# A change to a kernel

A Trainium2 kernel in Tile for eight cores. Each change is traced through the code before it is run; then its result is given, and at the end why.

## The inputs

From the reference program:

~~~python
kernel_name = 'mk_adaln_d1_jaxref_r8_e7967e'
~~~

The reference program's inputs, by name, type and shape, before any split over the cores:

~~~text
L0_attn_x: bfloat16 [4, 512, 256]
L0_attn_W_K: bfloat16 [16, 128, 256]
L0_attn_W_Q: bfloat16 [16, 128, 256]
L0_attn_W_V: bfloat16 [16, 128, 256]
L0_attn_W_O: bfloat16 [256, 2048]
L0_ffn_down_w: bfloat16 [256, 128]
L0_ffn_down_b: bfloat16 [128]
L0_ffn_up_w: bfloat16 [128, 256]
L0_ffn_up_b: bfloat16 [256]
L0_ffn_router_w: bfloat16 [256, 8]
L0_ffn_router_b: bfloat16 [8]
L0_ffn_shared_w1: bfloat16 [128, 128]
L0_ffn_shared_b1: bfloat16 [128]
L0_ffn_shared_w2: bfloat16 [128, 128]
L0_ffn_shared_b2: bfloat16 [128]
L0_ffn_core_w: bfloat16 [256, 256]
L0_ffn_core_b: bfloat16 [256]
L0_ffn_e0_w1: bfloat16 [128, 128]
L0_ffn_e0_b1: bfloat16 [128]
L0_ffn_e0_w2: bfloat16 [128, 128]
L0_ffn_e0_b2: bfloat16 [128]
L0_ffn_e1_w1: bfloat16 [128, 256]
L0_ffn_e1_b1: bfloat16 [256]
L0_ffn_e1_w2: bfloat16 [256, 128]
L0_ffn_e1_b2: bfloat16 [128]
L0_ffn_e2_w1: bfloat16 [128, 384]
L0_ffn_e2_b1: bfloat16 [384]
L0_ffn_e2_w2: bfloat16 [384, 128]
L0_ffn_e2_b2: bfloat16 [128]
L0_ffn_e3_w1: bfloat16 [128, 512]
L0_ffn_e3_b1: bfloat16 [512]
L0_ffn_e3_w2: bfloat16 [512, 128]
L0_ffn_e3_b2: bfloat16 [128]
L0_ffn_e4_w1: bfloat16 [128, 128]
L0_ffn_e4_b1: bfloat16 [128]
L0_ffn_e4_w2: bfloat16 [128, 128]
L0_ffn_e4_b2: bfloat16 [128]
L0_ffn_e5_w1: bfloat16 [128, 256]
L0_ffn_e5_b1: bfloat16 [256]
L0_ffn_e5_w2: bfloat16 [256, 128]
L0_ffn_e5_b2: bfloat16 [128]
L0_ffn_e6_w1: bfloat16 [128, 384]
L0_ffn_e6_b1: bfloat16 [384]
L0_ffn_e6_w2: bfloat16 [384, 128]
L0_ffn_e6_b2: bfloat16 [128]
L0_ffn_e7_w1: bfloat16 [128, 512]
L0_ffn_e7_b1: bfloat16 [512]
L0_ffn_e7_w2: bfloat16 [512, 128]
L0_ffn_e7_b2: bfloat16 [128]
L0_c: bfloat16 [4, 256]
L0_wmod: bfloat16 [256, 1536]
~~~

## The kernel

This version passes the check below.

~~~python
import math
from contextlib import ExitStack
import concourse.bass as bass
from concourse import mybir
from concourse.kernels.custom_comms.operand import DstId, remote_transfer
from concourse.libnrt import (
    PhysicalAddress,
    get_dma_mask_from_physical,
    logical_to_physical_core_id,
)
BF = mybir.dt.bfloat16
F32 = mybir.dt.float32
F16 = mybir.dt.float16
ACTF = mybir.ActivationFunctionType
ALU = mybir.AluOpType
POOL = mybir.EngineType.Pool
GUARD_ENGINES = mybir.ALL_ENGINES
LIMIT = 2048
WARM = 7
FILL = 3
HID = [128, 256, 384, 512, 128, 256, 384, 512]
COST_LAMBDA = 1e-07
NH = 8
SCALE = 1.0 / math.sqrt(128.0)
LN_EPS = 1e-05
def input_shard_spec():
    ab = ("core_a", "core_b")
    return {
        "L0_attn_x": (ab, None, None),
        "L0_c": (ab, None),
        "L0_attn_W_Q": ("hbm", None, None),
        "L0_attn_W_K": ("hbm", None, None),
        "L0_attn_W_V": ("hbm", None, None),
        "L0_attn_W_O": (None, "hbm"),
    }
def _phys(arm, rank):
    base = arm.logical - arm.logical % 8
    return logical_to_physical_core_id(base + rank, arm.node_id_4, trn_type="TRN2")
def _transfer(arm, dst_rank, src, dst, sem):
    pd = _phys(arm, dst_rank)
    pa = PhysicalAddress.from_phys(pd)
    mask = get_dma_mask_from_physical(arm.pa.phys, pd)
    return bin(mask).count("1"), remote_transfer(
        dst_ids=[DstId(rid=pa.rid, pnc=pa.pnc)],
        dma_engine_mask=mask,
        remote_sem=sem.sem,
        src=src,
        dst=dst,
    )
def kernel(tc, ins, outs):
    nc = tc.nc
    out = outs[0]
    I = {k[3:]: v for k, v in ins.items()}
    with ExitStack() as es:
        sb = es.enter_context(tc.tile_pool(name="sb", bufs=1))
        wk = es.enter_context(tc.tile_pool(name="wk", bufs=2))
        wk4 = es.enter_context(tc.tile_pool(name="wk4", bufs=4))
        wk3 = es.enter_context(tc.tile_pool(name="wk3", bufs=3))
        psc = es.enter_context(tc.tile_pool(name="psc", bufs=4, space=bass.MemoryType.PSUM))
        psz = es.enter_context(tc.tile_pool(name="psz", bufs=2, space=bass.MemoryType.PSUM))
        psg = es.enter_context(tc.tile_pool(name="psg", bufs=2, space=bass.MemoryType.PSUM))
        def sc_tile(dt=F32):
            return psc.tile([128, 512 if dt == F32 else 1024], dt, tag="sc", name="sc")
        def z_tile(dt=F32):
            return psz.tile([128, 512], dt, tag="z", name="z")
        def g_tile(dt=F32):
            return psg.tile([128, 512 if dt == F32 else 1024], dt, tag="g", name="g")
        x_sb = sb.tile([128, 4, 256], BF, name="x_sb")
        E = mybir.EngineType
        xs = I["attn_x"][0].rearrange("(t p) d -> p t d", p=128)
        for t in (0, 2):
            nc.sync.dma_start(out=x_sb[:, t : t + 2], in_=xs[:, t : t + 2])
        cT = sb.tile([128, 2], BF, name="cT")
        wmod = sb.tile([128, 2, 1536], BF, name="wmod")
        wm = I["wmod"].rearrange("(k p) j -> p k j", p=128)
        for k in range(2):
            nc.scalar.dma_start(
                out=cT[:, k : k + 1], in_=I["c"][0:1, k * 128 : (k + 1) * 128].rearrange("o p -> p o")
            )
        nc.sync.dma_start(out=wmod[:, :, 0:512], in_=wm[:, :, 0:512])
        wT = {w: sb.tile([128, 2, NH, 128], BF, name=f"wT{w}") for w in "QKV"}
        wOr = sb.tile([128, NH, 256], BF, name="wOr")
        for w in "QKV":
            if w == "V":
                nc.sync.dma_start(out=wmod[:, :, 512:1536], in_=wm[:, :, 512:1536])
            nc.sync.dma_start_transpose(
                out=wT[w][:].rearrange("p c h q -> p c (h q)"), in_=I[f"attn_W_{w}"].rearrange("h p d -> (h p) d")
            )
        nc.sync.dma_start_transpose(out=wOr[:], in_=I["attn_W_O"][:, :])
        recv = [sb.tile([128, 256], BF, name=f"recv{p}") for p in range(2)]
        gat = [sb.tile([128, 8, 256], BF, name=f"gat{p}") for p in range(2)]
        ident = sb.tile([128, 128], BF, name="ident")
        identh = sb.tile([128, 128], F16, name="identh")
        mhalf = sb.tile([128, 4], F32, name="mhalf")
        warm = sb.tile([128, 4], F32, name="warm")
        V = sb.tile([128, 4, NH, 132], BF, name="V")
        mv = sb.tile([128, 4, 2], F32, name="mv")
        rstd = sb.tile([128, 4], F32, name="rstd")
        hn = sb.tile([128, 4, 256], F16, name="hn")
        cf = sb.tile([128, 2], F32, name="cf")
        sc_f = sb.tile([128, 2], F32, name="sc_f")
        scb = sb.tile([128, 2], BF, name="scb")
        scbc = sb.tile([128, 2, 128], BF, name="scbc")
        def rstd_of(mv, n, dst):
            nc.vector.tensor_scalar(dst, mv, LN_EPS, None, ALU.add)
            nc.gpsimd.tensor_tensor(dst, dst, mhalf[:, 0:n], ALU.pow)
        brow = sb.tile([128, 128], BF, name="brow")
        onec = sb.tile([128, 1], F32, name="onec")
        NCH = 20
        off = [0, 1, 3, 6, 10, 11, 13, 16]
        sel = sb.tile([128, NCH + 1, 128], BF, name="sel")
        costv = sb.tile([128, 8], F32, name="costv")
        rbf = sb.tile([128, 8], F32, name="rbf")
        dTn = sb.tile([128, 128], BF, name="dTn")
        top2 = [sb.tile([128, 8], F32, name=f"top2_{p}") for p in range(2)]
        gates = [sb.tile([128, 128], F16, name=f"gate{p}") for p in range(2)]
        nmr = sb.tile([128, 4], F32, name="nmr")
        hT = sb.tile([128, 2, 512], F16, name="hT")
        mcol = sb.tile([128, 8], F32, name="mcol")
        wz = z_tile()
        def filler(n):
            for i in range(n):
                nc.tensor.matmul(
                    wz[:], lhsT=ident[:], rhs=gat[0][:, 0:2, :].rearrange("p a b -> p (a b)"), start=True, stop=True
                )
        def mod_cols(first, mp):
            for i in range(4):
                for k in range(2):
                    nc.tensor.matmul(
                        mp[:, i : i + 1],
                        lhsT=wmod[:, k, first + i * 128 : first + (i + 1) * 128],
                        rhs=scb[:, k : k + 1],
                        start=(k == 0),
                        stop=(k == 1),
                    )
        def mod_evac(dst, mp):
            nc.vector.tensor_copy(mcol[:, dst : dst + 2], mp[:, 0:2])
            nc.vector.tensor_scalar(mcol[:, dst + 2 : dst + 4], mp[:, 2:4], 1.0, None, ALU.add)
        with tc.manual_schedule(engines={E.DVE, E.Pool, E.Activation, E.PE}):
            nc.vector.memset(mhalf[:], -0.5)
            nc.vector.memset(brow[:], 0.0)
            nc.gpsimd.memset(ident[:], 1.0)
            nc.gpsimd.affine_select(
                out=ident[:], in_=ident[:], pattern=[[-1, 128]], compare_op=ALU.is_equal,
                fill=0.0, base=0, channel_multiplier=1,
            )
            nc.gpsimd.tensor_copy(identh[:], ident[:])
            nc.gpsimd.memset(V[:, :, :, 128:129], 1.0)
            nc.scalar.activation(warm[:], mhalf[:], ACTF.Exp)
            nc.vector.memset(gat[0][:], 0.0)
            nc.scalar.activation(cf[:], cT[:], ACTF.Exp, scale=-1.0)
            filler(WARM)
            side = [
                lambda: nc.vector.tensor_scalar(cf[:], cf[:], 1.0, None, ALU.add),
                lambda: nc.vector.reciprocal(cf[:], cf[:]),
                lambda: nc.vector.tensor_tensor(sc_f[:], cf[:], cT[:], ALU.mult),
                lambda: nc.vector.tensor_copy(scb[:], sc_f[:]),
            ]
            for t in range(4):
                st = wk.tile([128, 6], F32, tag="st", name="st")
                nc.vector.bn_stats(st[:], x_sb[:, t, :])
                nc.vector.bn_aggr(mv[:, t, :], st[:])
                if t % 2:
                    rstd_of(mv[:, t - 1 : t + 1, 1], 2, rstd[:, t - 1 : t + 1])
            tph = [g_tile(F16), g_tile(F16)]
            for t in range(4):
                if t == 0:
                    nc.vector.scalar_tensor_tensor(
                        nmr[:, 0:2], mv[:, 0:2, 0], -1.0, rstd[:, 0:2], ALU.mult, ALU.mult
                    )
                if t == 0:
                    side[0]()
                if t != 1:
                    nc.vector.tensor_scalar(
                        hn[:, t, :], x_sb[:, t, :], mv[:, t, 0:1], rstd[:, t : t + 1], ALU.subtract, ALU.mult
                    )
                    if t == 0:
                        for f in side[1:]:
                            f()
                else:
                    nc.scalar.activation(
                        hn[:, t, :], x_sb[:, t, :], ACTF.Identity, bias=nmr[:, t : t + 1], scale=rstd[:, t : t + 1]
                    )
                if t == 0:
                    mpz = z_tile()
                    mod_cols(0, mpz)
                    filler(FILL)
                for c in range(2):
                    nc.tensor.transpose(
                        tph[c][:, t * 128 : (t + 1) * 128], hn[:, t, c * 128 : (c + 1) * 128], identh[:]
                    )
            mod_evac(0, mpz)
            nc.vector.tensor_scalar(
                hT[:, 0, :], tph[0][:, 0:512], mcol[:, 2:3], mcol[:, 0:1], ALU.mult, ALU.add
            )
            nc.scalar.activation(
                hT[:, 1, :], tph[1][:, 0:512], ACTF.Identity, bias=mcol[:, 1:2], scale=mcol[:, 3:4]
            )
            nc.vector.tensor_copy(scbc[:], sc_f[:].unsqueeze(2).broadcast_to([128, 2, 128]))
            nc.gpsimd.memset(onec[:], 1.0)
            for e in range(4):
                nc.gpsimd.memset(costv[:, e::4], -COST_LAMBDA * 2.0 * 128 * HID[e])
            for z in (dTn, gates[0], gates[1]):
                nc.gpsimd.memset(z[:], 0.0)
            for z in top2:
                nc.gpsimd.memset(z[:], -3e38)
            nc.gpsimd.memset(sel[:], 1.0)
            nc.gpsimd.affine_select(
                out=sel[:], in_=sel[:], pattern=[[-1, NCH + 1], [0, 128]], compare_op=ALU.is_equal,
                fill=0.0, base=0, channel_multiplier=1,
            )
        down_w = sb.tile([128, 2, 128], BF, name="down_w")
        nc.sync.dma_start(out=down_w[:], in_=I["ffn_down_w"].rearrange("(c p) l -> p c l", p=128))
        rw = sb.tile([128, 2, 8], BF, name="rw")
        nc.sync.dma_start(out=rw[:], in_=I["ffn_router_w"].rearrange("(c p) l -> p c l", p=128))
        rb = sb.tile([128, 8], BF, name="rb")
        nc.sync.dma_start(
            out=rb[:], in_=I["ffn_router_b"].rearrange("(o e) -> o e", o=1).broadcast_to([128, 8])
        )
        b2 = sb.tile([8, 128], BF, name="b2")
        w1 = sb.tile([128, NCH + 1, 128], BF, name="w1")
        w2 = sb.tile([128, NCH + 1, 128], BF, name="w2")
        up_w = sb.tile([128, 256], BF, name="up_w")
        nc.sync.dma_start(out=up_w[:], in_=I["ffn_up_w"][:, :])
        core_w = sb.tile([128, 2, 256], BF, name="core_w")
        nc.sync.dma_start(out=core_w[:], in_=I["ffn_core_w"].rearrange("(c p) l -> p c l", p=128))
        obr = sb.tile([128, 2, 256], BF, name="obr")
        nc.sync.dma_start(out=obr[:, 0, :], in_=I["ffn_up_b"].rearrange("(o p) -> o p", o=1).broadcast_to([128, 256]))
        nc.sync.dma_start(out=obr[:, 1, :], in_=I["ffn_core_b"].rearrange("(o p) -> o p", o=1).broadcast_to([128, 256]))
        nc.sync.dma_start(out=w2[:, NCH, :], in_=I["ffn_shared_w2"][:, :])
        nc.sync.dma_start(out=w1[:, NCH, :], in_=I["ffn_shared_w1"][:, :])
        for e, h in enumerate(HID):
            o, n = off[e], h // 128
            nc.sync.dma_start(
                out=brow[o : o + n, :], in_=I[f"ffn_e{e}_b1"].rearrange("(n p) -> n p", p=128)
            )
            nc.sync.dma_start(
                out=w2[:, o : o + n, :], in_=I[f"ffn_e{e}_w2"].rearrange("(n q) l -> q n l", q=128)
            )
        for i, nm in enumerate(("shared_b1", "down_b", "shared_b2")):
            nc.sync.dma_start(
                out=brow[NCH + i : NCH + i + 1, :], in_=I[f"ffn_{nm}"].rearrange("(o p) -> o p", o=1)
            )
        for e, h in enumerate(HID):
            n = h // 128
            nc.sync.dma_start(out=b2[e : e + 1, :], in_=I[f"ffn_e{e}_b2"].rearrange("(o p) -> o p", o=1))
            nc.sync.dma_start(
                out=w1[:, off[e] : off[e] + n, :], in_=I[f"ffn_e{e}_w1"].rearrange("l (n q) -> l n q", q=128)
            )
        def vcopy(o, i):
            nc.vector.tensor_copy(o, i)
        def acopy(o, i):
            nc.scalar.copy(o, i)
        qkT = sb.tile([128, NH, 2, 512], BF, name="qkT")
        def pair(kind):
            return [sc_tile()[:], sc_tile()[:]] if kind == "sc" else [z_tile()[:], z_tile()[:]]
        def project_qk(h, kind):
            halves = pair(kind)
            for i, w in enumerate("QK"):
                for c in range(2):
                    nc.tensor.matmul(
                        halves[i], lhsT=wT[w][:, c, h, :], rhs=hT[:, c, :], start=(c == 0), stop=(c == 1)
                    )
                (acopy, vcopy)[i](qkT[:, h, i, :], halves[i])
        def project_v(t, kind):
            halves = pair(kind)
            for hg in range(2):
                for c in range(2):
                    nc.tensor.matmul(
                        halves[hg],
                        lhsT=hT[:, c, t * 128 : (t + 1) * 128],
                        rhs=wT["V"][:, c, hg * 4 : hg * 4 + 4, :],
                        start=(c == 0),
                        stop=(c == 1),
                    )
                (acopy, vcopy)[hg](
                    V[:, t, hg * 4 : hg * 4 + 4, 0:128], halves[hg].rearrange("p (b q) -> p b q", q=128)
                )
        def clamp_bc(first, name):
            gp = g_tile()
            for k in range(2):
                nc.tensor.matmul(
                    gp[:, 0:256], lhsT=scbc[:, k, :], rhs=wmod[:, k, first : first + 256],
                    start=(k == 0), stop=(k == 1),
                )
            gs = wk.tile([128, 256], F32, tag="gs", name="gs")
            sgn = wk.tile([128, 256], F32, tag="sgn", name="sgn")
            g = sb.tile([128, 256], F32, name=name)
            nc.scalar.copy(gs[:], gp[:, 0:256])
            nc.gpsimd.tensor_scalar(sgn[:], gs[:], 0.0, 2.0, ALU.is_ge, ALU.mult)
            nc.gpsimd.tensor_scalar(sgn[:], sgn[:], -1.0, None, ALU.add)
            nc.gpsimd.tensor_tensor(gs[:], sgn[:], gs[:], ALU.mult)
            nc.gpsimd.tensor_scalar(gs[:], gs[:], 0.25, None, ALU.max)
            nc.gpsimd.tensor_tensor(g[:], sgn[:], gs[:], ALU.mult)
            return g
        wOT = sb.tile([128, NH, 256], BF, name="wOT")
        def scale_wo(hg, ga):
            hs = slice(hg * 4, hg * 4 + 4)
            nc.vector.tensor_tensor(
                wOT[:, hs, :], wOr[:, hs, :], ga[:].unsqueeze(1).broadcast_to([128, 4, 256]), ALU.mult
            )
        upg = sb.tile([128, 256], BF, name="upg")
        coreg = sb.tile([128, 2, 256], BF, name="coreg")
        ob = sb.tile([128, 256], F32, name="ob")
        with tc.manual_schedule(engines={E.PE, E.Pool, E.DVE, E.Activation}):
            project_qk(0, "z")
            project_qk(1, "sc")
            project_qk(2, "sc")
            project_qk(3, "z")
            ga = clamp_bc(512, "ga")
            gb = clamp_bc(1280, "gb")
            project_qk(4, "sc")
            project_qk(5, "sc")
            project_qk(6, "z")
            project_qk(7, "sc")
            project_v(0, "sc")
            project_v(1, "z")
            mpz2 = g_tile()
            mod_cols(768, mpz2)
            mod_evac(4, mpz2)
            project_v(2, "sc")
            scale_wo(0, ga)
            project_v(3, "sc")
            nc.vector.memset(gat[1][:], 0.0)
        cc = es.enter_context(
            tc.collective(
                replica_groups=[list(range(8))],
                shared_outs=[recv[0][:], recv[1][:], gat[0][:], gat[1][:]],
                sems=4,
            )
        )
        R = [sb.tile([128, NH, 2], F32, name=f"R{p}") for p in range(2)]
        zT = [sb.tile([128, NH, 256], BF, name=f"zT{p}") for p in range(2)]
        ptile = {}
        znt = {}
        def scores(p, g):
            if p == 0:
                for h in (2 * g, 2 * g + 1):
                    s = sc_tile()
                    q = qkT[:, h, 0, :]
                    k = qkT[:, h, 1, :]
                    nc.tensor.matmul(s[:, 0:256], lhsT=k[:, 0:128], rhs=q[:, 0:256], start=True, stop=True)
                    nc.tensor.matmul(s[:, 256:384], lhsT=k[:, 128:256], rhs=q[:, 128:256], start=True, stop=True)
                    pT = wk4.tile([128, 3, 128], BF, tag="pT", name="pT")
                    nc.scalar.activation(pT[:].rearrange("p b q -> p (b q)"), s[:, 0:384], ACTF.Exp, scale=SCALE)
                    nc.gpsimd.affine_select(
                        out=pT[:, 0:3:2, :], in_=pT[:, 0:3:2, :], pattern=[[0, 2], [1, 128]],
                        compare_op=ALU.is_ge, fill=0.0, base=0, channel_multiplier=-1,
                    )
                    ptile[0, h] = pT
            else:
                q = qkT[:, g, 0, :]
                k = qkT[:, g, 1, :]
                s = sc_tile()
                s2 = sc_tile()
                nc.tensor.matmul(s[:, 0:256], lhsT=k[:, 256:384], rhs=q[:, 256:512], start=True, stop=True)
                nc.tensor.matmul(s[:, 256:384], lhsT=k[:, 384:512], rhs=q[:, 384:512], start=True, stop=True)
                for j in range(2):
                    nc.tensor.matmul(
                        s2[:, j * 256 : (j + 1) * 256], lhsT=k[:, j * 128 : (j + 1) * 128], rhs=q[:, 256:512],
                        start=True, stop=True,
                    )
                pT = wk3.tile([128, 7, 128], BF, tag="pTb", name="pTb")
                nc.scalar.activation(
                    pT[:, 0:3].rearrange("p b q -> p (b q)"), s[:, 0:384], ACTF.Exp, scale=SCALE
                )
                nc.gpsimd.affine_select(
                    out=pT[:, 0:3:2, :], in_=pT[:, 0:3:2, :], pattern=[[0, 2], [1, 128]],
                    compare_op=ALU.is_ge, fill=0.0, base=0, channel_multiplier=-1,
                )
                nc.scalar.activation(
                    pT[:, 3:7].rearrange("p b q -> p (b q)"), s2[:], ACTF.Exp, scale=SCALE
                )
                ptile[1, g] = pT
        BLK = ((((0, 0),), ((0, 1), (1, 2))), (((0, 3), (1, 5), (2, 0)), ((0, 4), (1, 6), (2, 1), (3, 2))))
        def attend(p, h):
            pT = ptile[p, h]
            z = z_tile()
            for t, blocks in enumerate(BLK[p]):
                for i, (j, b) in enumerate(blocks):
                    nc.tensor.matmul(
                        z[:, t * 129 : (t + 1) * 129], lhsT=pT[:, b, :], rhs=V[:, j, h, 0:129],
                        start=(i == 0), stop=(i == len(blocks) - 1),
                    )
            zv = z[:, 0:258].rearrange("p (t q) -> p t q", t=2)
            nc.vector.reciprocal(R[p][:, h, :], zv[:, :, 128])
            if h % 2 == 0:
                znt[p, h // 2] = wk3.tile([128, 2, 2, 128], BF, tag="zn", name="zn")
            nc.vector.tensor_tensor(
                znt[p, h // 2][:, h % 2], zv[:, :, 0:128],
                R[p][:, h, :].unsqueeze(2).broadcast_to([128, 2, 128]), ALU.mult,
            )
        def transpose_z(p, g, copy, tile=g_tile):
            tp = tile(BF)
            tv = tp[:, 0:512].rearrange("p (i t q) -> p i t q", i=2, t=2)
            for i in range(2):
                for t in range(2):
                    nc.tensor.transpose(tv[:, i, t, :], znt[p, g][:, i, t, :], ident[:])
            copy(zT[p][:, 2 * g : 2 * g + 2, :], tp[:, 0:512].rearrange("p (i q) -> p i q", i=2))
        x1 = [None, None]
        at = [sb.tile([128, 2, 256], BF, name=f"at{p}") for p in range(2)]
        def w_o_part(p, t, ps, heads):
            for h in heads:
                nc.tensor.matmul(
                    ps[:, 0:256], lhsT=zT[p][:, h, t * 128 : (t + 1) * 128], rhs=wOT[:, h, :],
                    start=(h == 0), stop=(h == NH - 1),
                )
        def w_o_copy(p, t, ps):
            (acopy, vcopy)[t](at[p][:, t, :], ps[:, 0:256])
        def exact_attention(p, ps):
            with tc.For_i(0, NH) as h:
                one = bass.ds(h, 1)
                for t in range(2):
                    nk = 2 * p + t + 1
                    s = z_tile()
                    n = nk * 128
                    nc.tensor.matmul(
                        s[:, 0:n], lhsT=qkT[:, one, 0, (nk - 1) * 128 : n].squeeze(1),
                        rhs=qkT[:, one, 1, 0:n].squeeze(1), start=True, stop=True,
                    )
                    sf = wk.tile([128, 512], F32, tag="fs", name="fs")
                    vcopy(sf[:, 0:n], s[:, 0:n])
                    nc.gpsimd.affine_select(
                        out=sf[:, n - 128 : n], in_=sf[:, n - 128 : n], pattern=[[-1, 128]],
                        compare_op=ALU.is_ge, fill=-1e30, base=0, channel_multiplier=1,
                    )
                    m = wk.tile([128, 2], F32, tag="fm", name="fm")
                    nc.vector.reduce_max(m[:, 0:1], sf[:, 0:n], axis=mybir.AxisListType.X)
                    nc.vector.tensor_scalar(sf[:, 0:n], sf[:, 0:n], m[:, 0:1], None, ALU.subtract)
                    nc.scalar.activation(sf[:, 0:n], sf[:, 0:n], ACTF.Exp, scale=SCALE)
                    nc.vector.reduce_sum(m[:, 1:2], sf[:, 0:n], axis=mybir.AxisListType.X)
                    nc.vector.reciprocal(m[:, 1:2], m[:, 1:2])
                    pn = wk.tile([128, 512], BF, tag="fp", name="fp")
                    nc.vector.tensor_scalar(pn[:, 0:n], sf[:, 0:n], m[:, 1:2], None, ALU.mult)
                    tp = psz.tile([128, 1024], BF, tag="z", name="zb")
                    for j in range(nk):
                        nc.tensor.transpose(tp[:, j * 128 : (j + 1) * 128], pn[:, j * 128 : (j + 1) * 128], ident[:])
                    pt = wk.tile([128, 512], BF, tag="ft", name="ft")
                    vcopy(pt[:, 0:n], tp[:, 0:n])
                    z = z_tile()
                    for j in range(nk):
                        nc.tensor.matmul(
                            z[:, 0:128], lhsT=V[:, j, one, 0:128].squeeze(1), rhs=pt[:, j * 128 : (j + 1) * 128],
                            start=(j == 0), stop=(j == nk - 1),
                        )
                    vcopy(zT[p][:, one, t * 128 : (t + 1) * 128].squeeze(1), z[:, 0:128])
            for t in range(2):
                w_o_part(p, t, ps[t], range(NH))
            if p == 1:
                nc.scalar.activation(warm[:], warm[:], ACTF.Gelu)
        okc = [None, None]
        ksum = [None, None]
        def check_1(p):
            a = wk.tile([128, 16], F32, tag="ka", name="ka")
            rv = R[p][:].rearrange("p h t -> p (h t)")
            nc.vector.tensor_scalar(a[:], rv, 2.0**-60, None, ALU.is_ge)
            ksum[p] = wk.tile([128, 1], F32, tag="kb", name="kb")
            nc.vector.scalar_tensor_tensor(a[:], rv, 2.0**60, a[:], ALU.is_le, ALU.mult, accum_out=ksum[p][:])
        def check_2(p):
            ps = z_tile()
            nc.tensor.matmul(ps[0:1, 0:1], lhsT=ksum[p][:], rhs=onec[:], start=True, stop=True)
            okc[p] = sb.tile([1, 1], mybir.dt.int32, name=f"ok{p}")
            vcopy(okc[p][:], ps[0:1, 0:1])
        def guard(p, ps):
            v = nc.values_load(okc[p][0:1, 0:1], engines=GUARD_ENGINES)
            with tc.If(v < LIMIT):
                exact_attention(p, ps)
        xa = [sb.tile([128, 256], F32, name=f"xa{p}") for p in range(2)]
        def send(p, half):
            for arm in tc.SwitchCoreId([POOL], n=256):
                me = arm.logical % 8
                oth = 1 - me % 2
                n, tr = _transfer(arm, me ^ 1, at[p][:, oth, :], recv[p][:], cc.sems[p])
                assert n == 16
                cc.remote_dma_fused([tr])
            nc.vector.tensor_tensor(
                xa[p][:], at[p][:, bass.ds(half, 1), :].squeeze(1),
                x_sb[:, bass.ds(half + 2 * p, 1), :].squeeze(1), ALU.add,
            )
        h2T = [sb.tile([128, 2, 128], F16, name=f"h2T{p}") for p in range(2)]
        def tiny(name, n=8, dt=F32):
            return wk.tile([128, n], dt, tag=name, name=name)
        def receive(p):
            cc.wait_inc(cc.sems[p], 16, acquire=[recv[p][:]])
            xf = sb.tile([128, 256], F32, name=f"x1_{p}")
            nc.vector.tensor_tensor(xf[:], xa[p][:], recv[p][:], ALU.add)
            x1[p] = xf
            st = tiny("st", 6)
            nc.vector.bn_stats(st[:], xf[:])
            mv2 = tiny("mv2", 2)
            nc.vector.bn_aggr(mv2[:], st[:])
            return mv2
        xo = [sb.tile([128, 256], F32, name=f"xo{p}") for p in range(2)]
        def add_bias(p):
            nc.gpsimd.tensor_tensor(xo[p][:], x1[p][:], ob[:], ALU.add)
        def receive_rs(mv2):
            rs = tiny("rs", 1)
            rstd_of(mv2[:, 1:2], 1, rs[:])
            return rs
        def receive_b(p, mv2, rs):
            xf = x1[p]
            h2n = tiny("h2n", 256, F16)
            nc.vector.tensor_scalar(h2n[:], xf[:], mv2[:, 0:1], rs[:], ALU.subtract, ALU.mult)
            return h2n
        def norm_t(p, h2n):
            tp = sc_tile(F16)
            for c in range(2):
                nc.tensor.transpose(tp[:, c * 128 : (c + 1) * 128], h2n[:, c * 128 : (c + 1) * 128], identh[:])
            return tp
        def norm_evac(p, tp, act):
            for c in range(2):
                src = tp[:, c * 128 : (c + 1) * 128]
                if c in act:
                    nc.scalar.activation(
                        h2T[p][:, c, :], src, ACTF.Identity, bias=mcol[:, 4 + c : 5 + c], scale=mcol[:, 6 + c : 7 + c]
                    )
                else:
                    nc.vector.tensor_scalar(
                        h2T[p][:, c, :], src, mcol[:, 6 + c : 7 + c], mcol[:, 4 + c : 5 + c], ALU.mult, ALU.add
                    )
        def route_mm(p):
            dn = sc_tile()
            lp = (z_tile, g_tile)[p]()
            for c in range(2):
                nc.tensor.matmul(lp[:, 0:8], lhsT=h2T[p][:, c, :], rhs=rw[:, c, :], start=(c == 0), stop=(c == 1))
                nc.tensor.matmul(dn[:, 0:128], lhsT=down_w[:, c, :], rhs=h2T[p][:, c, :], start=(c == 0), stop=(c == 1))
            return dn, lp
        def route_act(p, dn):
            gh = tiny("gh", 128, BF)
            nc.scalar.activation(gh[:], dn[:, 0:128], ACTF.Gelu, bias=bcol[:, NCH + 1 : NCH + 2])
            return gh
        def route_top(lp):
            lg = tiny("lg")
            nc.vector.tensor_tensor(lg[:], lp[:, 0:8], rbf[:], ALU.add)
            top = tiny("top")
            nc.vector.max(top[:], lg[:])
            dd = tiny("dd")
            nc.vector.tensor_scalar(dd[:], top[:], top[:, 0:1], None, ALU.subtract)
            return lg, top, dd
        def route_th(dd):
            th = tiny("th")
            nc.scalar.activation(th[:], dd[:], ACTF.Tanh, scale=0.5)
            return th
        def route_2(p, th, lg, top):
            t2 = top2[p]
            sg = tiny("sg")
            nc.gpsimd.tensor_scalar(sg[:], lg[:], top[:, 0:1], 2.0, ALU.is_ge, ALU.mult)
            den = tiny("den")
            nc.vector.tensor_scalar(den[:], th[:], -1.0, 1.0, ALU.mult, ALU.add)
            nc.vector.tensor_copy(t2[:, 0:2], top[:, 0:2])
            nc.vector.reciprocal(den[:], den[:])
            mr = tiny("mr")
            nc.vector.match_replace(mr[:], t2[:], lg[:], 3e38)
            ex = tiny("ex")
            ssum = tiny("ssum", 1)
            nc.vector.scalar_tensor_tensor(ex[:], th[:], 1.0, den[:], ALU.add, ALU.mult, accum_out=ssum[:])
            msk = tiny("msk")
            nc.vector.tensor_scalar(msk[:], mr[:], 3e38, 0.5, ALU.is_equal, ALU.mult)
            nc.vector.reciprocal(ssum[:], ssum[:])
            dp = tiny("dp", 1)
            nc.vector.scalar_tensor_tensor(dp[:], ex[:, 1:2], -1.0, ssum[:], ALU.add, ALU.mult)
            return dp, msk, sg
        def route_tq(dp):
            tq = tiny("tq", 1)
            nc.scalar.activation(tq[:], dp[:], ACTF.Tanh, scale=-0.5)
            return tq
        def route_3(p, tq, msk, sg):
            gt = tiny("gt")
            nc.vector.tensor_scalar(gt[:], sg[:], -1.0, tq[:], ALU.add, ALU.mult)
            nc.vector.scalar_tensor_tensor(gates[p][:, 0:8], gt[:], 1.0, msk[:], ALU.add, ALU.mult)
            g32 = None
            if p == 1:
                g32 = tiny("g32")
                nc.vector.scalar_tensor_tensor(g32[:], gt[:], 1.0, msk[:], ALU.add, ALU.mult)
            return gates[p], g32
        def hid_bias(c0):
            hp_ = sc_tile()
            nc.tensor.matmul(
                hp_[:], lhsT=brow[:], rhs=sel[:, c0 : c0 + 4, :], start=True, stop=False, skip_group_check=True
            )
            return hp_
        def hid_main(c0, hp_, gh):
            first = hp_ is None
            hp_ = sc_tile() if first else hp_
            for j in range(min(4, NCH + 1 - c0)):
                nc.tensor.matmul(
                    hp_[:, j * 128 : (j + 1) * 128], lhsT=w1[:, c0 + j, :], rhs=gh[:],
                    start=first, stop=True, skip_group_check=True,
                )
            return hp_
        def hid_act(c0, hp_, hid):
            nc.scalar.activation(
                hid[:, c0 : c0 + 4, :].rearrange("p a b -> p (a b)"), hp_[:], ACTF.Gelu
            )
        def hid_act_b(c0, hp_, hid):
            for j in range(min(4, NCH + 1 - c0)):
                nc.scalar.activation(
                    hid[:, c0 + j, :], hp_[:, j * 128 : (j + 1) * 128], ACTF.Gelu, bias=bcol[:, c0 + j : c0 + j + 1]
                )
        def y_mm(es, yp, hid):
            for k, e in enumerate(es):
                n = HID[e] // 128
                for j in range(n):
                    nc.tensor.matmul(
                        yp[:, k * 128 : (k + 1) * 128], lhsT=hid[:, off[e] + j, :],
                        rhs=w2[:, off[e] + j, :], start=(j == 0), stop=(j == n - 1),
                    )
            return yp
        def y_gate_act(es, yp, gy, g32):
            for k, e in enumerate(es):
                nc.scalar.activation(
                    gy[:, e, :], yp[:, k * 128 : (k + 1) * 128], ACTF.Copy, scale=g32[:, e : e + 1]
                )
        def y_gate(es, yp, gy, gate):
            n, e = len(es), es[0]
            nc.vector.tensor_tensor(
                gy[:, e : e + n, :], yp[:, 0 : n * 128].rearrange("p (e l) -> p e l", e=n),
                gate[:, e : e + n].unsqueeze(2).broadcast_to([128, n, 128]), ALU.mult,
            )
        def core_mm(gx):
            fo = sc_tile()
            for c in range(2):
                nc.tensor.matmul(fo[:, 0:256], lhsT=gx[:, c, :], rhs=coreg[:, c, :], start=(c == 0), stop=False)
            return fo
        def gate_t(gate):
            tp = g_tile(F16)
            nc.tensor.transpose(tp[:, 0:128], gate[:], identh[:])
            gT = wk.tile([128, 128], F16, tag="gT", name="gT")
            nc.vector.tensor_copy(gT[:], tp[:, 0:128])
            return gT
        def y_sum(tp, gy, gT, hid, es, first, last):
            for e in es:
                if e == 8:
                    nc.tensor.matmul(
                        tp[:, 0:128], lhsT=w2[:, NCH, :], rhs=hid[:, NCH, :], start=(e == first), stop=(e == last)
                    )
                elif e == 9:
                    nc.tensor.matmul(tp[:, 0:128], lhsT=negD[:], rhs=gT[:], start=(e == first), stop=(e == last))
                else:
                    nc.tensor.matmul(tp[:, 0:128], lhsT=gy[:, e, :], rhs=ident[:], start=(e == first), stop=(e == last))
        def y_evac(tp):
            yT = tiny("yT", 128, BF)
            nc.vector.tensor_scalar(yT[:], tp[:, 0:128], ct2[:], None, ALU.add)
            return yT
        def y_up(p, yT, fo):
            nc.tensor.matmul(fo[:, 0:256], lhsT=yT[:], rhs=upg[:], start=False, stop=True)
            res = sb.tile([128, 256], BF, name=f"res{p}")
            nc.vector.tensor_tensor(res[:], fo[:, 0:256], xo[p][:], ALU.add)
            return res
        def gather(p, res, queues):
            for arm in tc.SwitchCoreId([POOL], n=256):
                me = arm.logical % 8
                n, tr = _transfer(arm, 0, res[:], gat[p][:, me, :], cc.sems[2 + p])
                cc.remote_dma_fused([tr])
                if me == 0:
                    tot = sum(
                        bin(get_dma_mask_from_physical(_phys(arm, r), arm.pa.phys)).count("1") for r in range(8)
                    )
                    cc.wait_inc(cc.sems[2 + p], tot, acquire=[gat[p][:]])
            ov = out[:, :, :].rearrange("b (f h p) d -> p b f h d", f=2, h=2)
            for hh in range(2):
                queues[hh].dma_start(
                    out=ov[:, :, p, hh, :], in_=gat[p][:].rearrange("p (b h) d -> p b h d", h=2)[:, :, hh, :]
                )
        bcol = sb.tile([128, 40], F32, name="bcol")
        gb1 = sb.tile([128, NCH], BF, name="gb1")
        csum = sb.tile([128, 8], F32, name="csum")
        ct = sb.tile([128, 1], F32, name="ct")
        ct2 = sb.tile([128, 1], F32, name="ct2")
        negD = sb.tile([128, 128], BF, name="negD")
        def bias_cols():
            bp = g_tile(BF)
            nc.tensor.transpose(bp[:, 0:32], brow[0:32, :], ident[0:32, 0:32])
            nc.tensor.transpose(bp[:, 32:40], b2[:], ident[0:8, 0:8])
            nc.vector.tensor_copy(bcol[:], bp[:, 0:40])
        def const_mm():
            dps = g_tile()
            for e, h in enumerate(HID):
                n = h // 128
                for j in range(n):
                    nc.tensor.matmul(
                        dps[:, e : e + 1], lhsT=w2[:, off[e] + j, :], rhs=gb1[:, off[e] + j : off[e] + j + 1],
                        start=(j == 0), stop=(j == n - 1),
                    )
            dpsum.append(dps)
        dpsum = []
        def const_scale():
            dps = dpsum[0]
            nc.vector.tensor_scalar(dTn[:, 0:8], dps[:, 0:8], -1.0, None, ALU.mult)
            nc.vector.scalar_tensor_tensor(
                csum[:], dps[:, 0:8], 1.0, bcol[:, 32:40], ALU.mult, ALU.add, accum_out=ct[:]
            )
            nc.vector.scalar_tensor_tensor(ct2[:], bcol[:, NCH + 2 : NCH + 3], 0.1, ct[:], ALU.mult, ALU.add)
        def const_finish():
            dp2 = g_tile(BF)
            nc.tensor.transpose(dp2[:, 0:128], dTn[:], ident[:])
            nc.vector.tensor_copy(negD[:], dp2[:, 0:128])
        def scale_up():
            nc.gpsimd.tensor_tensor(upg[:], up_w[:], gb[:], ALU.mult)
        def scale_core(c):
            nc.gpsimd.tensor_tensor(coreg[:, c, :], core_w[:, c, :], gb[:], ALU.mult)
        def scale_bias():
            nc.gpsimd.tensor_tensor(ob[:], obr[:, 0, :], obr[:, 1, :], ALU.add)
            nc.gpsimd.tensor_tensor(ob[:], ob[:], gb[:], ALU.mult)
        def scale_shared():
            nc.gpsimd.tensor_scalar(w2[:, NCH, :], w2[:, NCH, :], 0.1, None, ALU.mult)
            nc.gpsimd.tensor_tensor(rbf[:], rb[:], costv[:], ALU.add)
        with tc.manual_schedule(engines={E.PE, E.Activation, E.DVE, E.Pool}):
            half = nc.vector.partition_id() % 2
            scores(0, 0)
            scores(0, 1)
            for g in range(4):
                attend(0, 2 * g)
                if g == 1:
                    scale_wo(1, ga)
                attend(0, 2 * g + 1)
                if g < 2:
                    scores(0, g + 2)
                else:
                    scores(1, g - 2)
                if g:
                    transpose_z(0, g - 1, vcopy)
            attend(1, 0)
            check_1(0)
            scores(1, 2)
            transpose_z(0, 3, vcopy)
            attend(1, 1)
            scores(1, 3)
            check_2(0)
            ps = [g_tile(), g_tile()]
            for t in range(2):
                w_o_part(0, t, ps[t], range(NH))
            guard(0, ps)
            w_o_copy(0, 0, ps[0])
            w_o_copy(0, 1, ps[1])
            send(0, half)
            attend(1, 2)
            scores(1, 4)
            transpose_z(1, 0, vcopy)
            attend(1, 3)
            scores(1, 5)
            scale_up()
            bias_cols()
            attend(1, 4)
            scores(1, 6)
            scale_core(0)
            transpose_z(1, 1, vcopy)
            n0 = receive(0)
            attend(1, 5)
            scores(1, 7)
            nc.scalar.activation(gb1[:], bcol[:, 0:NCH], ACTF.Gelu)
            rs0 = receive_rs(n0)
            scale_bias()
            scale_shared()
            scale_core(1)
            attend(1, 6)
            h2n = receive_b(0, n0, rs0)
            transpose_z(1, 2, acopy, sc_tile)
            attend(1, 7)
            ps = [g_tile(), g_tile()]
            for t in range(2):
                w_o_part(1, t, ps[t], range(0, 4))
            check_1(1)
            tp = norm_t(0, h2n)
            norm_evac(0, tp, (0, 1))
            transpose_z(1, 3, vcopy, sc_tile)
            check_2(1)
            for t in range(2):
                w_o_part(1, t, ps[t], range(4, 6))
            for t in range(2):
                w_o_part(1, t, ps[t], range(6, 8))
            guard(1, ps)
            w_o_copy(1, 0, ps[0])
            w_o_copy(1, 1, ps[1])
            send(1, half)
            dn, lp = route_mm(0)
            gh = route_act(0, dn)
            gx = wk.tile([128, 2, 128], BF, tag="gx", name="gx")
            nc.scalar.activation(gx[:], h2T[0][:], ACTF.Gelu)
            lg, top, dd = route_top(lp)
            add_bias(0)
            th = route_th(dd)
            n1 = receive(1)
            rs1 = receive_rs(n1)
            bs = [hid_bias(c0) for c0 in (0, 4, 8)]
            hid = wk.tile([128, NCH + 1, 128], BF, tag="hid", name="hid")
            gy = wk.tile([128, 9, 128], BF, tag="gy", name="gy")
            for c0, b in zip((0, 4, 8), bs):
                hid_main(c0, b, gh)
                hid_act(c0, b, hid)
            dp, msk, sg = route_2(0, th, lg, top)
            h2n = receive_b(1, n1, rs1)
            hid_act(12, hid_main(12, hid_bias(12), gh), hid)
            tq = route_tq(dp)
            hid_act(16, hid_main(16, hid_bias(16), gh), hid)
            hid_act_b(20, hid_main(20, None, gh), hid)
            lo, hi = (0, 1, 2, 3), (4, 5, 6, 7)
            ya = y_mm(lo, z_tile(), hid)
            const_mm()
            tp = norm_t(1, h2n)
            norm_evac(1, tp, ())
            yb = y_mm(hi, z_tile(), hid)
            gate, _ = route_3(0, tq, msk, sg)
            dn, lp = route_mm(1)
            gh = route_act(1, dn)
            lg, top, dd = route_top(lp)
            th = route_th(dd)
            add_bias(1)
            const_scale()
            y_gate(lo, ya, gy, gate)
            b = hid_bias(0)
            const_finish()
            hid1 = wk.tile([128, NCH + 1, 128], BF, tag="hid", name="hid")
            gy1 = wk.tile([128, 9, 128], BF, tag="gy", name="gy")
            hid_act(0, hid_main(0, b, gh), hid1)
            hid_act(4, hid_main(4, hid_bias(4), gh), hid1)
            gT = gate_t(gate)
            hid_act(8, hid_main(8, hid_bias(8), gh), hid1)
            dp, msk, sg = route_2(1, th, lg, top)
            ytp = g_tile()
            y_sum(ytp, gy, gT, hid, (8, 0, 1, 2, 3, 9), 8, 7)
            y_gate(hi, yb, gy, gate)
            hid_act(12, hid_main(12, hid_bias(12), gh), hid1)
            tq = route_tq(dp)
            hid_act_b(20, hid_main(20, None, gh), hid1)
            hid_act(16, hid_main(16, hid_bias(16), gh), hid1)
            y_sum(ytp, gy, gT, hid, hi, 8, 7)
            gate, g32 = route_3(1, tq, msk, sg)
            yT = y_evac(ytp)
            fo = core_mm(gx)
            ya = y_mm(lo, z_tile(), hid1)
            res = y_up(0, yT, fo)
            gather(0, res, (nc.sync, nc.sync))
            y_gate(lo, ya, gy1, gate)
            gT = gate_t(gate)
            yb = y_mm(hi[:3], z_tile(), hid1)
            gx1 = wk.tile([128, 2, 128], BF, tag="gx", name="gx")
            nc.scalar.activation(gx1[:], h2T[1][:], ACTF.Gelu)
            y_gate_act(hi[:3], yb, gy1, g32)
            yc = y_mm(hi[3:], sc_tile(), hid1)
            y_gate(hi[3:], yc, gy1, gate)
            ytp = g_tile()
            y_sum(ytp, gy1, gT, hid1, (8, 0, 1, 2, 3), 8, 6)
            fo = core_mm(gx1)
            y_sum(ytp, gy1, gT, hid1, (9, 7, 4, 5, 6), 8, 6)
            yT = y_evac(ytp)
            res = y_up(1, yT, fo)
            gather(1, res, (nc.sync, nc.scalar))
~~~

## The check

Each version is built for the chip and then run in the instruction-level simulator with its race detector on. The run must end, and the outputs must be finite and agree with the reference within bounds. A version can fail by a data race, a semaphore race, a deadlock, NaN or inf, wrong values, a read of memory that it has not written, or a refusal by the build. The simulator fills memory that was never written with NaN and refuses most reads of bytes that still belong to an earlier tile. Tile gives a tile its slot at its first write; tiles of one tag take their slots in the order in which the code first writes them, while other ready work may be reordered; a deadlock over slots is found when the kernel is built. The race detector takes semaphore waits and drains, with what follows from them, as order. Queue order serves between TensorE's matmuls and transposes, except in the row-tile case below; on another engine it does not order a compute instruction's write after an earlier compute instruction's read, whatever the distance. It also counts as data races, when nothing orders them, two engines on one PSUM bank and 32-partition quadrant, reads included; two matmuls from different row tiles of one tiling mode into one bank and quadrant; and two Pool instructions in which different Q7 cores both read or both write the same 16 partitions, the cores being counted from each operand's start partition. A wait on an engine's compute instruction covers its earlier compute instructions. Most reads of SBUF or PSUM bytes last written under another tensor's name are refused, padding included.

## Change 1, to the kernel above

~~~diff
--- before.py
+++ after.py
@@ -16,8 +16,7 @@
 POOL = mybir.EngineType.Pool
 GUARD_ENGINES = mybir.ALL_ENGINES
 LIMIT = 2048
-WARM = 7
-FILL = 3
+WARM = 10
 HID = [128, 256, 384, 512, 128, 256, 384, 512]
 COST_LAMBDA = 1e-07
 NH = 8
@@ -77,12 +76,12 @@
             nc.scalar.dma_start(
                 out=cT[:, k : k + 1], in_=I["c"][0:1, k * 128 : (k + 1) * 128].rearrange("o p -> p o")
             )
-        nc.sync.dma_start(out=wmod[:, :, 0:512], in_=wm[:, :, 0:512])
+        nc.sync.dma_start(out=wmod[:, :, 0:768], in_=wm[:, :, 0:768])
         wT = {w: sb.tile([128, 2, NH, 128], BF, name=f"wT{w}") for w in "QKV"}
         wOr = sb.tile([128, NH, 256], BF, name="wOr")
         for w in "QKV":
             if w == "V":
-                nc.sync.dma_start(out=wmod[:, :, 512:1536], in_=wm[:, :, 512:1536])
+                nc.sync.dma_start(out=wmod[:, :, 768:1536], in_=wm[:, :, 768:1536])
             nc.sync.dma_start_transpose(
                 out=wT[w][:].rearrange("p c h q -> p c (h q)"), in_=I[f"attn_W_{w}"].rearrange("h p d -> (h p) d")
             )
@@ -133,6 +132,26 @@
                         start=(k == 0),
                         stop=(k == 1),
                     )
+        def clamp_mm(first, tile=z_tile):
+            gp = tile()
+            for k in range(2):
+                nc.tensor.matmul(
+                    gp[:, 0:256], lhsT=scbc[:, k, :], rhs=wmod[:, k, first : first + 256],
+                    start=(k == 0), stop=(k == 1),
+                )
+            return gp
+        def clamp_g():
+            return clamp_mm(1280, g_tile)
+        def clamp_ops(gp, eng, name):
+            gs = wk.tile([128, 256], F32, tag="gs", name="gs")
+            sgn = wk.tile([128, 256], F32, tag="sgn", name="sgn")
+            g = sb.tile([128, 256], F32, name=name)
+            nc.scalar.activation(gs[:], gp[:, 0:256], ACTF.Copy, scale=2.0)
+            return g, [
+                lambda: eng.tensor_scalar(sgn[:], gs[:], 0.0, 0.5, ALU.is_ge, ALU.subtract),
+                lambda: eng.tensor_scalar(gs[:], gs[:], 0.0, 0.5, ALU.abs_max, ALU.max),
+                lambda: eng.tensor_tensor(g[:], sgn[:], gs[:], ALU.mult),
+            ]
         def mod_evac(dst, mp):
             nc.vector.tensor_copy(mcol[:, dst : dst + 2], mp[:, 0:2])
             nc.vector.tensor_scalar(mcol[:, dst + 2 : dst + 4], mp[:, 2:4], 1.0, None, ALU.add)
@@ -181,14 +200,15 @@
                     nc.scalar.activation(
                         hn[:, t, :], x_sb[:, t, :], ACTF.Identity, bias=nmr[:, t : t + 1], scale=rstd[:, t : t + 1]
                     )
+                    nc.scalar.copy(scbc[:], sc_f[:].unsqueeze(2).broadcast_to([128, 2, 128]))
                 if t == 0:
                     mpz = z_tile()
                     mod_cols(0, mpz)
-                    filler(FILL)
                 for c in range(2):
                     nc.tensor.transpose(
                         tph[c][:, t * 128 : (t + 1) * 128], hn[:, t, c * 128 : (c + 1) * 128], identh[:]
                     )
+            gaps = clamp_mm(512)
             mod_evac(0, mpz)
             nc.vector.tensor_scalar(
                 hT[:, 0, :], tph[0][:, 0:512], mcol[:, 2:3], mcol[:, 0:1], ALU.mult, ALU.add
@@ -196,7 +216,7 @@
             nc.scalar.activation(
                 hT[:, 1, :], tph[1][:, 0:512], ACTF.Identity, bias=mcol[:, 1:2], scale=mcol[:, 3:4]
             )
-            nc.vector.tensor_copy(scbc[:], sc_f[:].unsqueeze(2).broadcast_to([128, 2, 128]))
+            ga, ops = clamp_ops(gaps, nc.vector, "ga")
             nc.gpsimd.memset(onec[:], 1.0)
             for e in range(4):
                 nc.gpsimd.memset(costv[:, e::4], -COST_LAMBDA * 2.0 * 128 * HID[e])
@@ -262,6 +282,7 @@
                         halves[i], lhsT=wT[w][:, c, h, :], rhs=hT[:, c, :], start=(c == 0), stop=(c == 1)
                     )
                 (acopy, vcopy)[i](qkT[:, h, i, :], halves[i])
+            between(1)
         def project_v(t, kind):
             halves = pair(kind)
             for hg in range(2):
@@ -276,40 +297,29 @@
                 (acopy, vcopy)[hg](
                     V[:, t, hg * 4 : hg * 4 + 4, 0:128], halves[hg].rearrange("p (b q) -> p b q", q=128)
                 )
-        def clamp_bc(first, name):
-            gp = g_tile()
-            for k in range(2):
-                nc.tensor.matmul(
-                    gp[:, 0:256], lhsT=scbc[:, k, :], rhs=wmod[:, k, first : first + 256],
-                    start=(k == 0), stop=(k == 1),
-                )
-            gs = wk.tile([128, 256], F32, tag="gs", name="gs")
-            sgn = wk.tile([128, 256], F32, tag="sgn", name="sgn")
-            g = sb.tile([128, 256], F32, name=name)
-            nc.scalar.copy(gs[:], gp[:, 0:256])
-            nc.gpsimd.tensor_scalar(sgn[:], gs[:], 0.0, 2.0, ALU.is_ge, ALU.mult)
-            nc.gpsimd.tensor_scalar(sgn[:], sgn[:], -1.0, None, ALU.add)
-            nc.gpsimd.tensor_tensor(gs[:], sgn[:], gs[:], ALU.mult)
-            nc.gpsimd.tensor_scalar(gs[:], gs[:], 0.25, None, ALU.max)
-            nc.gpsimd.tensor_tensor(g[:], sgn[:], gs[:], ALU.mult)
-            return g
+            between(1)
         wOT = sb.tile([128, NH, 256], BF, name="wOT")
-        def scale_wo(hg, ga):
-            hs = slice(hg * 4, hg * 4 + 4)
-            nc.vector.tensor_tensor(
-                wOT[:, hs, :], wOr[:, hs, :], ga[:].unsqueeze(1).broadcast_to([128, 4, 256]), ALU.mult
-            )
+        def scale_wo(h):
+            nc.vector.tensor_tensor(wOT[:, h, :], wOr[:, h, :], ga[:], ALU.mult)
+        fill = []
+        def between(n):
+            for _ in range(min(n, len(fill))):
+                fill.pop(0)()
         upg = sb.tile([128, 256], BF, name="upg")
         coreg = sb.tile([128, 2, 256], BF, name="coreg")
         ob = sb.tile([128, 256], F32, name="ob")
         with tc.manual_schedule(engines={E.PE, E.Pool, E.DVE, E.Activation}):
-            project_qk(0, "z")
-            project_qk(1, "sc")
+            fill += ops + [lambda h=h: scale_wo(h) for h in range(NH)]
+            between(2)
+            project_qk(0, "sc")
+            project_qk(1, "z")
             project_qk(2, "sc")
             project_qk(3, "z")
-            ga = clamp_bc(512, "ga")
-            gb = clamp_bc(1280, "gb")
             project_qk(4, "sc")
+            nc.gpsimd.memset(gat[1][:], 0.0)
+            gb, gops = clamp_ops(clamp_g(), nc.gpsimd, "gb")
+            for f in gops:
+                f()
             project_qk(5, "sc")
             project_qk(6, "z")
             project_qk(7, "sc")
@@ -319,9 +329,8 @@
             mod_cols(768, mpz2)
             mod_evac(4, mpz2)
             project_v(2, "sc")
-            scale_wo(0, ga)
             project_v(3, "sc")
-            nc.vector.memset(gat[1][:], 0.0)
+            between(len(fill))
         cc = es.enter_context(
             tc.collective(
                 replica_groups=[list(range(8))],
@@ -711,8 +720,6 @@
             scores(0, 1)
             for g in range(4):
                 attend(0, 2 * g)
-                if g == 1:
-                    scale_wo(1, ga)
                 attend(0, 2 * g + 1)
                 if g < 2:
                     scores(0, g + 2)
~~~

### Trace

1. The hunks in order.
 - `WARM = 10`, `FILL` gone: more matmuls into `wz` before the first norm, none after `mpz`.
 - `wmod` DMAs split at column 768 instead of 512.
 - New `clamp_mm`, `clamp_g`, `clamp_ops`: z or g PSUM tiles, tags `gs` and `sgn`, tiles `ga` and `gb`.
 - `scbc` is written by `nc.scalar.copy` at t == 1, no longer by DVE after `hT`. `filler(FILL)` is removed.
 - `gaps = clamp_mm(512)` follows the transposes; `clamp_ops(gaps, nc.vector, "ga")` follows `hT`.
 - `project_qk` and `project_v` end with `between(1)`. `scale_wo` now takes one head.
 - Second block: queue `fill`, the sc/z kinds of heads 0 and 1 swapped, `gat[1]` memset on Pool, `gb` after head 4.
 - `scale_wo(1, ga)` leaves the attention loop.

2. The `wmod` split. `mod_cols(0, mpz)` reads columns 0 to 511 and `clamp_mm(512)` reads 512 to 767; both lie inside `wmod[:, :, 0:768]`. `mod_cols(768, mpz2)` reads 768 to 1279 and `clamp_g` reads 1280 to 1535; both lie inside the second DMA. The two DMAs cover all 1536 columns once, so no column is left unwritten.

3. `scbc`. Does the ACT copy come after its source? `sc_f` is written by `side[2]`, run at t == 0 through `for f in side[1:]`. The copy is written at t == 1, after that. Its input is a [128, 2, 128] view with a zero step on a free dimension, fp32 to bf16. Dim 0 still steps one row, so the operand is legal, and ScalarE reads and writes SBUF. DVE reaches `side` without needing ACT's `hn[:, 1]`, and ACT needs only `nmr` and `rstd` before its t == 1 work. There is no cycle.

4. The z slots, two of them. First writes in order: `wz` takes slot 0 (ten fillers), `mpz` slot 1, `gaps` slot 0. `wz` has no reader, and its last accessor is now the tenth filler, ahead of `gaps` on PE, so slot 0 can be released. Next come `project_qk(1, "z")`'s two halves. One waits for `mod_evac(0, mpz)` on DVE, the other for the ACT copy `nc.scalar.activation(gs[:], gp[:, 0:256], ACTF.Copy, scale=2.0)`. Both are written in the first block, before any evacuation of head 1. Could ACT be stuck ahead of that copy? It is preceded by `hT[:, 1, :]`, which needs `tph[1]` and `mcol`; these rest on PE transposes and `mod_evac`, neither waiting on head 1. The order is acyclic.

5. The g slots, two. `tph[0]` and `tph[1]` are freed by the two `hT` writes; then `clamp_g` takes one and `mpz2` the other. The old code wrote four g tiles before `mpz2` and this one writes three. `mpz2` is evacuated by `mod_evac(4, mpz2)`. The next g use is `transpose_z` in the attention block, by which time both readers have been issued. Head 0 now takes sc slots 0 and 1, head 2 the other two, and heads 4 and 5 reuse them after their copies. Nothing waits on a later instruction.

6. `fill` by count. Contents: 3 `ops` plus 8 `scale_wo`, eleven. `between(2)` pops `sgn` and `gs`. Head 0 pops the product that writes `ga`. Head 1 pops `scale_wo(0)`, head 4 `scale_wo(3)`, head 7 `scale_wo(6)`; `project_v(0)` pops `scale_wo(7)`. That is 2 + 8 + 1 = 11, so later calls pop nothing and `between(len(fill))` is `between(0)`. `ga` is written before the first `scale_wo`, and `h=h` binds each head separately. All eight heads of `wOT` are written before `w_o_part` reads any, which settles the removal of `scale_wo(1, ga)`.

7. Could `scale_wo` on DVE block for ever on `wOr`? `wOr` comes from the last `dma_start_transpose` on sync. The sync DMAs ahead of it are input loads with no dependence on DVE's second block. It may stall, but it ends. `between` and `fill` are defined before the first call, and `ga` is assigned before the lambdas run.

8. The arithmetic. The copy gives 2v. `sgn` = (2v ≥ 0) − 0.5, that is ±0.5. The second operation takes abs_max with 0, giving |2v|, then max with 0.5. The product is ±0.5 · max(2|v|, 0.5) = ±max(|v|, 0.25), the old clamp, with scaling by powers of two exact. v = −0.1 gives −0.5 · 0.5 = −0.25; v = 1 gives 1. Is `abs_max` accepted on Pool and does it take both magnitudes? The Trainium skill does not say; the name carries that meaning. This stays the one residual doubt.

9. Tags and hazards in the clamp. `gs` and `sgn` have two buffers and exactly two tiles each, `ga`'s and `gb`'s, so neither waits for a slot. The `gs` rewrite follows a read of `gs` by the same engine. Queue order alone would not serve there, but these are ordinary tile accesses outside any critical section, so Tile tracks the write after read and emits the wait. Pool operands all start at partition 0 and span 128, so each Q7 core stays on its own 16 partitions. The PSUM read for `gb` is on ACT, so Pool never touches PSUM.

10. `gat[1]`. The memset moves to Pool after head 4, still before `tc.collective(... shared_outs=[..., gat[1][:]])`. Tile orders a Pool write as it did the DVE one, and no reader stands between. `gat[0]` keeps its DVE memset ahead of the fillers, which read `gat[0]` and `ident`. The SBUF tile list is unchanged in shapes; only where tiles are created moves.

11. Weighing. No cycle, unwritten read or shared PSUM bank came out. The riskiest new access is `gaps` taking a z slot; the copy inside `clamp_ops`, placed in the first block ahead of head 1, closes it. `abs_max` on Pool remains a small open risk. The forecast is that the version will pass.

Verdict before the run: it passes the check (chance of passing: 87 in 100).

### Result

The version was refused by the build.

~~~text
AssertionError: tensor_scalar on nc.gpsimd: op0=abs_max and op1=max must each be one of bypass, add, subtract, mult, max, min, is_equal, is_gt, is_ge, is_le, is_lt, the Pool engine's TENSOR_SCALAR op set (neuron-cc: NCC_IXCG966 "Instruction engine check failed (Pool)"; a bit-vector op pair is a Vector-engine-only form there, NCC_IBIR766). not_equal and the bit-vector ops run on nc.vector.tensor_scalar; divide, pow, mod and abs_max on neither engine's tensor_scalar
~~~

## Trying a fix

Step 8 left this open: `ALU.abs_max` on Pool. The message rejects op0=abs_max on nc.gpsimd, reached by `clamp_ops(clamp_g(), nc.gpsimd, "gb")`, and bars it from nc.vector's tensor_scalar, hence `ga` too. The magnitude must come from allowed operations in the list both calls share: multiply by `sgn`, then max with 0.25 and double.

~~~diff
--- before.py
+++ after.py
@@ -150,5 +150,6 @@
             return g, [
                 lambda: eng.tensor_scalar(sgn[:], gs[:], 0.0, 0.5, ALU.is_ge, ALU.subtract),
-                lambda: eng.tensor_scalar(gs[:], gs[:], 0.0, 0.5, ALU.abs_max, ALU.max),
+                lambda: eng.tensor_tensor(gs[:], sgn[:], gs[:], ALU.mult),
+                lambda: eng.tensor_scalar(gs[:], gs[:], 0.25, 2.0, ALU.max, ALU.mult),
                 lambda: eng.tensor_tensor(g[:], sgn[:], gs[:], ALU.mult),
             ]
~~~

With gs = 2v and sgn = ±0.5, the product is |v|; max and mult give 2·max(|v|, 0.25), and the last product restores the sign exactly. Every tensor_scalar pair is in the message's Pool set. `fill` grows to twelve: 2 + 8 + 2 pops empty it by `project_v(1)`, with `ga` written before `scale_wo(0)`. No tile is added. A fault hidden behind the refusal, in slots or races, is the remaining risk and looks small. Chance of passing: 88 in 100.

The patched version passed the check.

The pass confirms that the build accepts the four-operation clamp on both engines and that the check met no second fault behind the refusal; the patched version was not run on a chip. The patch cures the fault and keeps the change whole. It gives up the three-operation form: each clamp has one instruction more, and every `scale_wo` call moves one pop later. The printed code shows no other `abs_max` to mend.

## Why change 1 failed

The op set belongs to the instruction on its engine, and the message is its source: each op of a Pool `tensor_scalar` must be in the printed list. Before the change, `clamp_bc` took the magnitude by a multiply with the sign and used `is_ge`, `mult`, `add` and `max`, all in that list. The `ga` lambda on `nc.vector` is called earlier, by `between(2)`; why it did not stop the build first is not shown.

On a chip. The build refuses this version, so no program exists and nothing reaches a chip.

The trace in hindsight. Step 8 asked the right question, "Is `abs_max` accepted on Pool", then leaned on "the name carries that meaning". That answers what the op computes and says nothing of whether Pool's `tensor_scalar` accepts it. Step 11 kept it as "a small open risk" and ranked the `gaps` slot above it.

The printed code gave a warning: the kernel that passes uses `abs_max` nowhere. A new ALU op on Pool had no support there and needed a check against Pool's op set before the slots were weighed. Step 8 also asked only about Pool, although `ga` sends the same op to Vector.

The value arithmetic of step 8 and the count of eleven in step 6 hold on recount for the version as traced; the patched version queues twelve. Step 3's "ACT needs only `nmr` and `rstd`" leaves out `sc_f`, which the `scbc` copy at t == 1 reads; its finding of no cycle stands, since DVE writes `sc_f` without waiting for `hn[:, 1]`.

To carry over. When a change brings in an ALU op, check that op against the op set of the particular instruction on each engine that issues it, every engine a helper is called with included; a meaningful op name does not show that the instruction accepts it there.
